# A change to a kernel

A Trainium2 kernel in raw Bass. Each change is traced through the code before it is run; then its result is given, and at the end why.

## The inputs

From the reference program:

~~~python
kernel_name = 'mk_xattn_ffn_d1_seqx_r4_3d2392'
~~~

The reference program's inputs, by name, type and shape:

~~~text
x: float32 [32, 128, 1024]
ctx_4096: float32 [32, 128, 1024]
L0_xattn_Wq: float32 [512, 128]
L0_xattn_Wkv: float32 [1024, 128]
L0_xattn_Wout: float32 [128, 512]
L0_xattn_b_out: float32 [128]
L0_xattn_g: float32 [1, 128, 1]
L0_ffn_A: float32 [64, 16, 1024]
L0_ffn_B: float32 [64, 1024, 16]
L0_ffn_Wr: float32 [64, 1024]
~~~

## The kernel

This version passes the check below. Parts that the changes do not touch are left out, as marked.

~~~python
from contextlib import ExitStack
import concourse.bass as bass
from concourse import mybir
F32 = mybir.dt.float32
F32R = mybir.dt.float32r
ALU = mybir.AluOpType
ACT = mybir.ActivationFunctionType
X = mybir.AxisListType.X
P = 128
BANK = 512
BATCHES, N = 32, 1024
HEADS, DH = 8, 64
HD = HEADS * DH
CH = HD // P
NCH = N // P
EXPERTS, RANK, TOPK = 64, 16, 16
# ... lines 17 to 21 left out
def wait_for(eng, sem, value):
    if isinstance(value, int) and value <= 0:
        return
    eng.wait_ge(sem, value)
def per_row(col, groups, width):
    return col.unsqueeze(2).broadcast_to([col.shape[0], groups, width])
def split_products(pe, out, stat_hi, stat_lo, mov_hi, mov_lo, first, last):
# ... lines 29 to 138 stand in the diff
        ctx_lo = sb("ctx_lo", [P, 2, N], F32R)
        xn = sb("xn", [P, N])
        xn_hi = sb("xn_hi", [P, 2, N], F32R)
        xn_lo = sb("xn_lo", [P, 2, N], F32R)
        cT_hi = sb("cT_hi", [P, NCH, P], F32R)
        cT_lo = sb("cT_lo", [P, NCH, P], F32R)
        ek = sb("ek", [P, 2, CH, N])
        eq = sb("eq", [P, 2, NCH, HD])
        kT = sb("kT", [P, 2, 2, HD])
        kT_hi = sb("kT_hi", [P, 2, 2, HD], F32R)
        kT_lo = sb("kT_lo", [P, 2, 2, HD], F32R)
        q_hi = sb("qh", [P, 2, N], F32R)
        q_lo = sb("ql", [P, 2, N], F32R)
        t_hi = sb("t_hi", [P, HD], F32R)
        t_lo = sb("t_lo", [P, HD], F32R)
        m_full = sb("m_full", [P, CH, P])
        m_hi = sb("m_hi", [P, CH, P], F32R)
        m_lo = sb("m_lo", [P, CH, P], F32R)
        o_sb = sb("o_sb", [P, 2, N])
        k_min = sb("k_min", [P, 2, CH])
        k_sum = sb("k_sum", [P, 2, CH])
        k_inv = sb("k_inv", [P, CH])
        q_max = sb("q_max", [P, 4, 2 * HEADS])
        q_sum = sb("q_sum", [P, 4, 2 * HEADS])
        q_inv = sb("q_inv", [P, 4, 2 * HEADS])
        stats = sb("stats", [P, 2, 6])
        mv = sb("mv", [P, 2])
# ... lines 166 to 171 stand in the diff
        k_made, c_turned, q_made = sem("k_made"), sem("c_turned"), sem("q_made")
        kT_turned, q_turned = sem("kT_turned"), sem("q_turned")
        t_part, m_made, o_part = sem("t_part"), sem("m_made"), sem("o_part")
        k_min_ready, q_max_ready, q_shifted = sem("k_min_ready"), sem("q_max_ready"), sem("q_shifted")
# ... lines 176 to 191 left out
        def slot(job):
            return ps[:, RING.index(job) % SLOTS]
        def flat(job):
            return slot(job).rearrange("p a b -> p (a b)")
        acc = ps[:, SLOTS]
# ... lines 197 to 212 left out
        def each_step(eng, step):
            for s in range(FIRST_STEP, FULL_FROM):
# ... lines 215 to 220 left out
        STAGES = ("X", "K", "Q", "C", "KT", "M", "QT", "O")
        block = ctx.enter_context(nc.Block())
        @block.sync
        def _(sp):
            def load_context(b, p):
                wait_for(sp, ctx_lo_ready, b - 1)
                wait_for(sp, c_turned, b - 1)
                sp.dma_start(ctx_sb[:, p, :], context[b]).then_inc(ctx_loaded[p], 16)
            def load_x(b, p):
                wait_for(sp, xn_ready, b - 1)
                sp.dma_start(x_sb[:, p, :], x[b]).then_inc(x_loaded[p], 16)
# ... lines 232 to 243 stand in the diff
        @block.gpsimd
        def _(pool):
            def rstd_x(b):
                pool.wait_ge(veps_ready, b + 1)
                wait_for(pool, xn_ready, b)
                pool.tensor_tensor(rstd[:, :], veps[:, :], w["minus_half"][:, :], ALU.pow).then_inc(rstd_ready, 1)
            def context_hi(b, p):
                pool.wait_ge(ctx_loaded[p], 8 * (b - p) + 16)
                wait_for(pool, k_made, CH * (b - 1))
                pool.tensor_tensor(ctx_hi[:, p, :], ctx_sb[:, p, :], w["one"][:, 0:1].broadcast_to([P, N]),
                                   ALU.mult).then_inc(ctx_hi_ready, 1)
            def context_lo(b, p):
                pool.wait_ge(ctx_hi_ready, b + 1)
                pool.tensor_tensor(ctx_lo[:, p, :], ctx_sb[:, p, :], ctx_hi[:, p, :].bitcast(F32),
                                   ALU.subtract).then_inc(ctx_lo_ready, 1)
            def x_lo(b, p):
                wait_for(pool, q_made, 4 * (b - 1))
                pool.wait_ge(xn_hi_ready, b + 1)
                pool.tensor_tensor(xn_lo[:, p, :], xn[:, :], xn_hi[:, p, :].bitcast(F32),
                                   ALU.subtract).then_inc(xn_lo_ready, 1)
            def norm_queries(b, p, i):
                pool.wait_ge(q_inv_ready, 4 * b + i + 1)
                v = eq[:, p, 2 * i:2 * i + 2, :].rearrange("p n (h d) -> p (n h) d", d=DH)
                pool.tensor_tensor(v, v, per_row(q_inv[:, i, :], 2 * HEADS, DH), ALU.mult).then_inc(q_normed, 1)
            def keys_lo(b, i):
                pool.wait_ge(kT_hi_ready, 4 * b + i + 1)
                pool.tensor_tensor(kT_lo[:, i % 2, :, :], kT[:, i % 2, :, :], kT_hi[:, i % 2, :, :].bitcast(F32),
                                   ALU.subtract).then_inc(kT_lo_ready, 1)
            def step(s, par, edge):
                X_, K, Q, C, KT, M, QT, O = (on(k, s, edge) for k in STAGES)
# ... lines 274 to 285 left out
                if Q:
                    norm_queries(s, par, 1)
                if X_:
                    x_lo(s + 1, 1 - par)
                if Q:
                    norm_queries(s, par, 2)
            each_step(pool, step)
        @block.scalar
        def _(act):
            def keys_copy(b, i):
                act.wait_ge(kT_turned, 4 * b + i + 1)
                wait_for(act, kT_lo_ready, 4 * b + i - 1)
                act.copy(kT[:, i % 2, :, :], slot(f"KT{i}")).then_inc(kT_copied, 1)
            def keys_hi(b, i):
                act.wait_ge(kT_copied, 4 * b + i + 1)
                wait_for(act, t_part, 4 * b + i - 1)
                act.copy(kT_hi[:, i % 2, :, :], kT[:, i % 2, :, :]).then_inc(kT_hi_ready, 1)
            def query_hi(b, j):
                act.wait_ge(q_turned, 4 * b + j + 1)
                wait_for(act, o_part, 4 * b + j - 1)
                act.copy(q_hi[:, j % 2, :], flat(f"QT{j}")).then_inc(q_hi_ready, 1)
# ... lines 307 to 310 left out
            def exp_keys(b, p, i):
                act.wait_ge(k_min_ready, 4 * b + i + 1)
                act.activation(ek[:, p, i, :], flat(f"K{i}"), ACT.Exp, bias=k_min[:, p, i:i + 1], scale=-1.0,
# ... lines 314 to 319 stand in the diff
                               scale=1.0).then_inc(o_copied, 1)
            def weighted_hi(b):
                act.wait_ge(t_part, 4 * b + 4)
                wait_for(act, m_made, b)
                act.copy(t_hi[:, :], acc[:, 0]).then_inc(t_hi_ready, 1)
            def folded_hi(b):
                act.wait_ge(m_scaled, 2 * b + 2)
                wait_for(act, o_part, 4 * b)
                act.copy(m_hi[:, :, :], m_full[:, :, :]).then_inc(m_hi_ready, 1)
            def norm_x(b, p):
                act.wait_ge(shift_ready, b + 1)
                wait_for(act, xn_lo_ready, b)
                act.activation(xn[:, :], x_sb[:, p, :], ACT.Identity, bias=shift[:, 0:1],
                               scale=rstd[:, 0:1]).then_inc(xn_ready, 1)
            def x_hi(b, p):
                act.wait_ge(xn_ready, b + 1)
                wait_for(act, q_made, 4 * (b - 1))
                act.copy(xn_hi[:, p, :], xn[:, :]).then_inc(xn_hi_ready, 1)
            def context_turned_hi(b):
                act.wait_ge(c_turned, b + 1)
                wait_for(act, t_part, 4 * b)
# ... lines 341 to 346 stand in the diff
                if O:
                    output(s - 2, par)
                if KT:
# ... lines 350 to 387 left out
                    exp_keys(s, par, 3)
                if C:
                    context_turned_hi(s)
# ... lines 391 to 396 stand in the diff
                                  ALU.subtract).then_inc(q_lo_ready, 1)
            def max_queries(b, i):
                dve.wait_ge(q_made, 4 * b + i + 1)
                src = flat(f"Q{i}").rearrange("p (g d) -> p g d", d=DH)
                dve.tensor_reduce(q_max[:, i, :], src, X, ALU.max).then_inc(q_max_ready, 1)
            def shift_queries(b, p, i):
                dve.wait_ge(q_max_ready, 4 * b + i + 1)
                src = flat(f"Q{i}").rearrange("p (g d) -> p g d", d=DH)
                dst = eq[:, p, 2 * i:2 * i + 2, :].rearrange("p n (h d) -> p (n h) d", d=DH)
                dve.tensor_tensor(dst, src, per_row(q_max[:, i, :], 2 * HEADS, DH),
                                  ALU.subtract).then_inc(q_shifted, 1)
            def sum_queries(b, p, i):
                dve.wait_ge(q_exp, 4 * b + i + 1)
                v = eq[:, p, 2 * i:2 * i + 2, :].rearrange("p n (h d) -> p (n h) d", d=DH)
                dve.tensor_reduce(q_sum[:, i, :], v, X, ALU.add).then_inc(q_summed, 1)
# ... lines 412 to 415 left out
            def min_keys(b, p, i):
                dve.wait_ge(k_made, 4 * b + i + 1)
                dve.tensor_reduce(k_min[:, p, i:i + 1], flat(f"K{i}"), X, ALU.min).then_inc(k_min_ready, 1)
# ... lines 419 to 427 left out
            def shift_x(b):
                dve.wait_ge(rstd_ready, b + 1)
                wait_for(dve, xn_ready, b)
                dve.scalar_tensor_tensor(out=shift[:, :], in0=mv[:, 0:1], scalar=-1.0, in1=rstd[:, :],
                                         op0=ALU.mult, op1=ALU.mult).then_inc(shift_ready, 1)
            def scale_m(b, p):
# ... lines 434 to 438 left out
                made = flat("M0").rearrange("p (j h c) -> p j h c", j=CH, h=2)
                for h in range(2):
                    r = slice(h * DH, (h + 1) * DH)
                    dve.scalar_tensor_tensor(out=m_full[r, :, :], in0=made[r, :, h, :], scalar=DH ** -0.5,
                                             in1=per_row(k_inv[r, :], CH, P), op0=ALU.mult,
                                             op1=ALU.mult).then_inc(m_scaled, 1)
            def weighted_lo(b):
                dve.wait_ge(t_hi_ready, b + 1)
                dve.tensor_tensor(t_lo[:, :], acc[:, 0], t_hi[:, :].bitcast(F32), ALU.subtract).then_inc(t_lo_ready, 1)
            def folded_lo(b):
                dve.wait_ge(m_hi_ready, b + 1)
                dve.tensor_tensor(m_lo[:, :, :], m_full[:, :, :], m_hi[:, :, :].bitcast(F32),
                                  ALU.subtract).then_inc(m_lo_ready, 1)
            def context_turned_lo(b):
                dve.wait_ge(cT_hi_ready, b + 1)
                dve.tensor_tensor(cT_lo[:, :, :].rearrange("p a b -> p (a b)"), flat("C0"),
                                  cT_hi[:, :, :].rearrange("p a b -> p (a b)").bitcast(F32),
# ... lines 456 to 461 stand in the diff
                    invert_sums(s - 1, 2)
                if Q:
                    shift_queries(s, par, 0)
# ... lines 465 to 515 left out
                    sum_queries(s, par, 2)
                if C:
                    context_turned_lo(s)
# ... lines 519 to 524 stand in the diff
                    pe.wait_ge(ctx_lo_ready, s + 1)
# ... lines 526 to 532 stand in the diff
                wait_slot(pe, f"Q{i}", s, edge)
                if i == 0:
                    pe.wait_ge(xn_lo_ready, s + 1)
                out = slot(f"Q{i}")
# ... lines 537 to 543 stand in the diff
                pe.wait_ge(q_normed, 4 * (s - 1) + 4)
                out = flat(f"QT{j}")
                for n in range(NCH):
                    last = pe.transpose(out[:, n * P:(n + 1) * P], eq[:, 1 - par, n, j * P:(j + 1) * P], ident[:, :])
                last.then_inc(q_turned, 1)
            def turn_keys(s, par, i, edge):
# ... lines 550 to 552 left out
                for n in range(2):
                    for j in range(CH):
                        c = (2 * i + n) * P
                        last = pe.transpose(out[:, n, j * P:(j + 1) * P], ek[:, 1 - par, j, c:c + P], ident[:, :])
                last.then_inc(kT_turned, 1)
            def turn_context(s, par, edge):
# ... lines 559 to 561 left out
                for n in range(NCH):
                    last = pe.transpose(out[:, n * P:(n + 1) * P], ctx_sb[:, par, n * P:(n + 1) * P], ident[:, :])
                last.then_inc(c_turned, 1)
            def add_output(b, j):
# ... lines 566 to 569 left out
                for n in range(2):
                    c = slice(n * BANK, (n + 1) * BANK)
                    last = split_products(pe, acc[:, n], m_hi[:, j, :], m_lo[:, j, :], q_hi[:, j % 2, c],
                                          q_lo[:, j % 2, c], j == 0, j == CH - 1)
                last.then_inc(o_part, 1)
# ... lines 575 to 580 stand in the diff
                    last = split_products(pe, acc[:, 0], cT_hi[:, 2 * i + n, :], cT_lo[:, 2 * i + n, :],
                                          kT_hi[:, i % 2, n, :], kT_lo[:, i % 2, n, :],
                                          i == 0 and n == 0, i == CH - 1 and n == 1)
                last.then_inc(t_part, 1)
            def fold(s, edge):
                wait_slot(pe, "M0", s, edge)
                pe.wait_ge(t_lo_ready, s - 1 + 1)
# ... lines 588 to 597 stand in the diff
                    queries(s, par, 0, edge)
                if O:
                    add_output(s - 2, 3)
# ... lines 601 to 644 left out
GROUPS = ((0, EXPERTS + 2 * P), (EXPERTS + 2 * P, EXPERTS + 5 * P), (EXPERTS + 5 * P, EXPERTS + 8 * P))
A_JOBS = 1 + KCH
WEIGHT_JOBS = A_JOBS + KCH
def expert_mix(nc, ident, ps, w, x, o_dram, A, B, Wr, out):
    with ExitStack() as ctx:
        def sb(name, shape, dt=F32):
            return ctx.enter_context(nc.sbuf_tensor(name, shape, dt))
        def sem(name):
            return ctx.enter_context(nc.semaphore(name))
        ra = [sb(f"w_ra_{part}", [P, NCH, EXPERTS + KR], F32R) for part in ("hi", "lo")]
        wb = [sb(f"w_b_{part}", [P, KCH, N], F32R) for part in ("hi", "lo")]
        (ra_hi, ra_lo), (b_hi, b_lo) = ra, wb
        b_rows = sb("b_rows", [P, 2, NCH, P])
# ... lines 658 to 685 left out
        RAW = len(raw)
# ... lines 687 to 701 left out
        OT = YT = XT = ps[:, 0]
        HT = ps[:, 1, 0]
        H = [ps[:, 2, 0], ps[:, 2, 1], ps[:, 1, 1]]
        R = ps[:, 3]
        flat = "p a b -> p (a b)"
        def weight_slot(n):
            pair = ((2, 3, 1) if n < A_JOBS else (3, 0, 1))[n % 3]
            width = EXPERTS if n == 0 else P
            return ps[:, pair].rearrange("p a (b c) -> p (a b) c", c=P)[:, :, 0:width]
# ... lines 711 to 716 left out
        def weight_jobs(t, place):
            return {(-1, "o"): range(0, 4), (-1, "y"): range(4, 7), (-1, "x"): range(7, A_JOBS),
                    (0, "scores"): range(A_JOBS, WEIGHT_JOBS)}.get((t, place), ()) if isinstance(t, int) else ()
        def order_rows(eng, op, m):
# ... lines 721 to 724 left out
            op(b_rows[:, m % 2, :, :].rearrange("p j (k r) -> p k j r", k=8),
# ... lines 726 to 734 left out
        block = ctx.enter_context(nc.Block())
        @block.sync
        def _(sp):
            def load(b, p):
                wait_for(sp, o_turned, b - 1)
                sp.dma_start(o_sb[:, p, :], o_dram[b]).then_inc(o_loaded[p], 16)
                wait_for(sp, x2_ready, b - 1)
                sp.dma_start(x_sb[:, p, :], x[b]).then_inc(x_loaded[p], 16)
            def load_weights():
                a_v = A.rearrange("k r d -> (k r) d")
                for n in range(WEIGHT_JOBS):
                    before = n - RAW
                    if 0 <= before < A_JOBS:
                        sp.wait_ge(w_turned, before + 1)
                    elif before >= A_JOBS:
                        m = before - A_JOBS
                        sp.wait_ge(b_ordered[m % 2], m // 2 + 1)
                    if n == 0:
                        dst, src = raw[0][0:EXPERTS, :], Wr
                    elif n < A_JOBS:
                        dst, src = raw[n % RAW], a_v[(n - 1) * P:n * P, :]
                    else:
                        m = n - A_JOBS
                        dst = raw[n % RAW].rearrange("p (k m) -> p k m", k=8)
                        src = B[m * 8:(m + 1) * 8].rearrange("k (p j) r -> p k (j r)", j=NCH)
                    sp.dma_start(dst, src).then_inc(raw_loaded[n % RAW], 16)
                for i in range(2):
                    sp.wait_ge(b_ordered[i], KCH // 2)
            def step(t, par, mix, ahead, rest_):
                if ahead and (not isinstance(t, int) or t + 2 < BATCHES):
                    load(t + 2, par)
                if rest_:
                    sp.wait_ge(added, t)
                    sp.dma_start(out[t - 1], out_sb[:, :]).then_inc(stored, 16)
            load(0, 0)
            load_weights()
            for t in (-1, 0, 1, 2):
                step(t, t % 2, t >= 0, True, t >= 1)
            with sp.Fori(0, (BATCHES - 4) // 2 - 1) as i:
                for k in range(2):
                    step(2 * i + 3 + k, (3 + k) % 2, True, True, True)
            for t in range(BATCHES - 3, BATCHES + 1):
                step(t, t % 2, True, t < BATCHES - 1, True)
            sp.wait_ge(stored, 16 * BATCHES)
        @block.gpsimd
        def _(pool):
            def step(t, par, mix, ahead, rest_):
                if ahead:
                    b = t + 1
                    pool.wait_ge(var_ready, b + 1)
                    wait_for(pool, y_ready, b)
                    pool.tensor_tensor(rstd_c[:, :], var_c[:, :], w["minus_half"][:, 0:1].broadcast_to([P, NCH]),
                                       ALU.pow).then_inc(rstd_c_ready, 1)
                    pool.wait_ge(veps_ready, b + 1)
                    wait_for(pool, xn_ready, b)
                    pool.tensor_tensor(rstd[:, :], veps[:, :], w["minus_half"][:, :], ALU.pow).then_inc(rstd_ready, 1)
            each_step(pool, step)
        @block.scalar
        def _(act):
            def weights(t, place):
                for n in weight_jobs(t, place):
                    m = n - A_JOBS
                    if m >= 0 and m % 2 == 0 and m + 2 < KCH:
                        order_rows(act, act.copy, m + 2)
                    act.wait_ge(w_turned, n + 1)
                    act.copy(weight_part(0, n), weight_slot(n)).then_inc(w_hi_ready, 1)
            def turned_hidden(t, half):
                act.wait_ge(h_turned, 2 * t + half + 1)
                wait_for(act, r_made, t)
                dst = hT_hi[:, half * 4:half * 4 + 4, :].rearrange(flat)
                act.copy(dst, HT).then_inc(h_hi_ready, 1)
            def step(t, par, mix, ahead, rest_):
                b = t + 1
                if isinstance(t, int) and t == 0:
                    order_rows(act, act.copy, 0)
                weights(t, "scores")
                if mix:
                    act.wait_ge(neg_top_ready, t + 1)
                    wait_for(act, gate_step, 3 * t)
                    act.activation(e_all[:, :], score[:, :], ACT.Exp, bias=neg_top[:, 0:1],
                                   scale=1.0).then_inc(e_all_ready, 1)
                if ahead:
# ... lines 817 to 819 left out
                if mix:
                    act.wait_ge(top_step, 2 * t + 2)
                    wait_for(act, gate_step, 3 * t)
                    act.activation(e_rest[:, :], rest[:, 1, :], ACT.Exp, bias=neg_top[:, 0:1],
                                   scale=1.0).then_inc(e_rest_ready, 1)
                weights(t, "o")
                if ahead:
                    act.wait_ge(shift_ready, b + 1)
                    act.wait_ge(y_turned, b + 1)
                    act.activation(work[:, :], x2[:, 1 - par, :], ACT.Identity, bias=shift[:, 0:1],
                                   scale=rstd[:, 0:1]).then_inc(xn_ready, 1)
                weights(t, "y")
                if mix:
                    turned_hidden(t, 0)
                if ahead:
                    act.wait_ge(x_turned, b + 1)
                    wait_for(act, h_made, 3 * b)
                    act.copy(xT_hi[:, :, :].rearrange(flat), XT.rearrange(flat)).then_inc(x_hi_ready, 1)
                weights(t, "x")
                if mix:
                    turned_hidden(t, 1)
            each_step(act, step)
        @block.vector
        def _(dve):
            def weights(t, place):
                for n in weight_jobs(t, place):
                    m = n - A_JOBS
                    if m >= 0 and m % 2 == 1 and m + 2 < KCH:
                        order_rows(dve, dve.tensor_copy, m + 2)
                    dve.wait_ge(w_hi_ready, n + 1)
                    dve.tensor_tensor(weight_part(1, n), weight_slot(n), weight_part(0, n).bitcast(F32),
                                      ALU.subtract).then_inc(w_lo_ready, 1)
            def gate_hidden(t, g):
                dve.wait_ge(h_made, 3 * t + g + 1)
                if g == 0:
                    dve.wait_ge(gates_ready, t + 1)
                wait_for(dve, h_turned, 2 * t - 1 if g == 0 else 2 * t)
                lo, hi = (max(c - EXPERTS, 0) for c in GROUPS[g])
                k0, k1 = lo // RANK, hi // RANK
                c0 = EXPERTS if g == 0 else 0
                dve.tensor_tensor(hg[:, lo:hi].rearrange("p (k r) -> p k r", r=RANK),
                                  H[g][:, c0:c0 + hi - lo].rearrange("p (k r) -> p k r", r=RANK),
                                  per_row(gate[:, k0:k1], k1 - k0, RANK), ALU.mult).then_inc(h_gated, 1)
            def turned_hidden(t, half):
                dve.wait_ge(h_hi_ready, 2 * t + half + 1)
                c = slice(half * 4, half * 4 + 4)
                dve.tensor_tensor(hT_lo[:, c, :].rearrange(flat), HT, hT_hi[:, c, :].rearrange(flat).bitcast(F32),
                                  ALU.subtract).then_inc(h_lo_ready, 1)
            def top_scores(t):
# ... lines 869 to 875 left out
                dve.tensor_scalar(neg_top[:, :], top[:, 0, 0:1], -1.0, None, ALU.mult).then_inc(neg_top_ready, 1)
# ... lines 877 to 881 left out
            def gates(t):
                dve.wait_ge(e_all_ready, t + 1)
                dve.wait_ge(e_rest_ready, t + 1)
                dve.tensor_tensor(gate_raw[:, :], e_all[:, :], e_rest[:, :], ALU.subtract).then_inc(gate_step, 1)
                dve.wait_ge(gate_step, 3 * t + 1)
                dve.tensor_reduce(gate_sum[:, :], gate_raw[:, :], X, ALU.add).then_inc(gate_step, 1)
# ... lines 888 to 890 left out
                dve.tensor_scalar(gate[:, :], gate_raw[:, :], gate_inv[:, 0:1], MIX_SCALE, ALU.mult,
                                  ALU.mult).then_inc(gates_ready, 1)
            def step(t, par, mix, ahead, rest_):
                b, p = t + 1, 1 - par
                if isinstance(t, int) and t == 0:
                    order_rows(dve, dve.tensor_copy, 1)
                weights(t, "scores")
                if mix:
                    top_scores(t)
                if ahead:
                    dve.wait_ge(squared, b + 1)
                    dve.tensor_reduce(var_c[:, :], work[:, :].rearrange("p (n c) -> p n c", c=P), X,
                                      ALU.add).then_inc(var_sum, 1)
                    dve.wait_ge(var_sum, b + 1)
                    dve.tensor_scalar(var_c[:, :], var_c[:, :], 1.0 / P, EPS, ALU.mult, ALU.add).then_inc(var_ready, 1)
                if mix:
                    gates(t)
                if ahead:
                    dve.wait_ge(rstd_c_ready, b + 1)
                    dve.tensor_tensor(work[:, :].rearrange("p (n c) -> p n c", c=P),
                                      OT.rearrange("p a (b c) -> p (a b) c", c=P), per_row(rstd_c[:, :], NCH, P),
                                      ALU.mult).then_inc(y_ready, 1)
                if mix:
                    gate_hidden(t, 0)
                weights(t, "o")
# ... lines 916 to 919 left out
                if ahead:
# ... lines 921 to 923 left out
                    wait_for(dve, added, b - 1)
                    dve.scalar_tensor_tensor(out=x2[:, p, :], in0=YT.rearrange(flat), scalar=w["g"][:, 0:1],
                                             in1=x_sb[:, p, :], op0=ALU.mult, op1=ALU.add).then_inc(x2_ready, 1)
# ... lines 927 to 932 stand in the diff
                    dve.tensor_scalar(veps[:, :], mv[:, 1:2], EPS, None, ALU.add).then_inc(veps_ready, 1)
                    dve.wait_ge(rstd_ready, b + 1)
                    dve.scalar_tensor_tensor(out=shift[:, :], in0=mv[:, 0:1], scalar=-1.0, in1=rstd[:, :],
# ... lines 936 to 942 stand in the diff
                    dve.wait_ge(x_hi_ready, b + 1)
                    dve.tensor_tensor(xT_lo[:, :, :].rearrange(flat), XT.rearrange(flat),
                                      xT_hi[:, :, :].rearrange(flat).bitcast(F32), ALU.subtract).then_inc(x_lo_ready, 1)
                weights(t, "x")
                if mix:
                    turned_hidden(t, 1)
            each_step(dve, step)
        @block.tensor
        def _(pe):
            def turn(dst, src, done):
                for n in range(src.shape[1] // P):
                    last = pe.transpose(dst[:, n * P:(n + 1) * P], src[:, n * P:(n + 1) * P], ident[:, :])
                last.then_inc(done, 1)
            def weights(t, place):
                for n in weight_jobs(t, place):
                    m = n - A_JOBS
                    if m >= 0:
                        pe.wait_ge(b_ordered[m % 2], m // 2 + 1)
                    else:
                        pe.wait_ge(raw_loaded[n % RAW], 16 * (n // RAW + 1))
                    if n >= 3:
                        pe.wait_ge(w_lo_ready, n - 2)
                    rows = slice(0, EXPERTS if n == 0 else P)
                    for j in range(NCH):
                        src = b_rows[:, m % 2, j, :] if m >= 0 else raw[n % RAW][rows, j * P:(j + 1) * P]
                        last = pe.transpose(weight_slot(n)[:, j, :], src, ident[rows, rows])
                    last.then_inc(w_turned, 1)
            def hidden(g, chunks):
                c0, c1 = GROUPS[g]
                for n in chunks:
                    last = split_products(pe, H[g][:, 0:c1 - c0], xT_hi[:, n, :], xT_lo[:, n, :],
                                          ra_hi[:, n, c0:c1], ra_lo[:, n, c0:c1], n == 0, n == NCH - 1)
                return last
            def result(chunks):
                for q in chunks:
                    for d in range(2):
                        last = split_products(pe, R[:, d], hT_hi[:, q, :], hT_lo[:, q, :],
                                              b_hi[:, q, d * BANK:(d + 1) * BANK],
                                              b_lo[:, q, d * BANK:(d + 1) * BANK], q == 0, q == KCH - 1)
                return last
            def step(t, par, mix, ahead, rest_):
                b, p = t + 1, 1 - par
                if mix:
                    if isinstance(t, int) and t == 0:
# ... lines 987 to 990 left out
                weights(t, "scores")
                if isinstance(t, int) and t == 0:
                    pe.wait_ge(w_lo_ready, WEIGHT_JOBS)
                if ahead:
                    pe.wait_ge(o_loaded[p], 8 * (b - p) + 16)
                    if not mix:
                        wait_for(pe, x_lo_ready, b)
                    turn(OT.rearrange(flat), o_sb[:, p, :], o_turned)
                weights(t, "o")
# ... lines 1000 to 1002 left out
                if mix:
                    wait_for(pe, h_gated, 3 * (t - 1) + 2)
                    hidden(1, range(NCH // 2))
                if ahead:
                    pe.wait_ge(y_ready, b + 1)
                    turn(YT.rearrange(flat), work[:, :], y_turned)
                weights(t, "y")
                if mix:
# ... lines 1011 to 1020 left out
                if ahead:
# ... lines 1022 to 1024 left out
                weights(t, "x")
                if mix:
# ... lines 1027 to 1030 left out
def xattn_ffn(nc, x, context, Wq, Wkv, Wout, b_out, g, A, B, Wr, out):
    o_dram = nc.dram_tensor("attention_out", (BATCHES, P, N), F32).ap()
    with ExitStack() as ctx:
        def sb(name, shape, dt=F32):
            return ctx.enter_context(nc.sbuf_tensor(name, shape, dt))
        ps = ctx.enter_context(nc.psum_tensor("ps", [P, 4, 2, BANK], F32))
# ... lines 1037 to 1048 stand in the diff
def kernel(**inputs):
    import numpy as _np
    import concourse.bacc as _bacc
    from concourse import mybir as _mybir
# ... lines 1053 to 1055 left out
    for name in _INS:
        a = _np.ascontiguousarray(inputs[name])
        arrays[f"in_{name}"] = a
        args.append(nc.dram_tensor(f"in_{name}", a.shape, _mybir.dt.from_np(a.dtype), kind="ExternalInput").ap())
# ... lines 1060 to 1063 left out
~~~

## The check

Each version is built for the chip and then run in the instruction-level simulator with its race detector on. The run must end, and the outputs must be finite and agree with the reference within bounds. A version can fail by a data race, a semaphore race, a deadlock, NaN or inf, wrong values, a read of memory that it has not written, or a refusal by the build. The simulator fills memory that was never written with NaN and refuses most reads of bytes that still belong to an earlier tile.

## Change 1, to the kernel above

~~~diff
--- before.py
+++ after.py
@@ -29,110 +29,21 @@
     pe.matmul(out, stat_hi, mov_hi, start=first, stop=False)
     pe.matmul(out, stat_hi, mov_lo, start=False, stop=False)
     return pe.matmul(out, stat_lo, mov_hi, start=False, stop=last)
-def attention_weights(nc, ident, ps, w, Wq, Wkv, Wout, b_out, g):
-    with ExitStack() as ctx:
-        def sb(name, shape, dt=F32):
-            return ctx.enter_context(nc.sbuf_tensor(name, shape, dt))
-        def sem(name):
-            return ctx.enter_context(nc.semaphore(name))
-        wq_raw = sb("wq_raw", [P, CH, P])
-        wk_raw = sb("wk_raw", [P, CH, P])
-        wv_raw = sb("wv_raw", [P, CH, P])
-        wo_raw = sb("wo_raw", [P, HD])
-        b_rows = sb("bias_rows", [P, P])
-        b_col = sb("b_col", [P, 1])
-        b_mean = sb("b_mean", [P, 1])
-        wo_sum = sb("wo_sum", [P, CH])
-        wo_mean = sb("wo_mean", [P, CH])
-        wo_pairs = sb("wo_pairs", [P, CH, 2, P])
-        weights_loaded = sem("weights_loaded")
-        ident_zeroed = sem("ident_zeroed")
-        ident_ready = sem("ident_ready")
-        turned = sem("turned")
-        wo_step = sem("wo_step")
-        b_step = sem("b_step")
-        wo_centred = sem("wo_centred")
-        hi_ready = sem("hi_ready")
-        lo_ready = sem("lo_ready")
-        folded = sem("folded")
-        qT, kT, oT, z = ps[:, 0, 0], ps[:, 0, 1], ps[:, 1, 0], ps[:, 2]
-        block = ctx.enter_context(nc.Block())
-        @block.sync
-        def _(sp):
-            for dst, src in ((wq_raw[:, :, :], Wq.rearrange("(j p) c -> p j c", p=P)),
-                             (wk_raw[:, :, :], Wkv[0:HD, :].rearrange("(j p) c -> p j c", p=P)),
-                             (wv_raw[:, :, :], Wkv[HD:2 * HD, :].rearrange("(j p) c -> p j c", p=P)),
-                             (wo_raw[:, :], Wout),
-                             (b_rows[:, :], b_out.rearrange("(a c) -> a c", a=1).broadcast_to([P, P])),
-                             (b_col[:, :], b_out.rearrange("(c a) -> c a", a=1)),
-                             (w["g"][:, :], g.rearrange("a c b -> (a c) b"))):
-                sp.dma_start(dst, src).then_inc(weights_loaded, 16)
-        @block.gpsimd
-        def _(pool):
-            pool.memset(w["minus_half"][:, :], -0.5)
-            pool.memset(w["one"][:, :], 1.0)
-            pool.memset(ident[:, :], 0.0).then_inc(ident_zeroed, 1)
-            pool.wait_ge(ident_zeroed, 1)
-            pool.affine_select(out=ident[:, :], in_=ident[:, :], compare_op=ALU.not_equal, fill=1.0,
-                               base=0, pattern=[[-1, P]], channel_multiplier=1).then_inc(ident_ready, 1)
-        @block.tensor
-        def _(pe):
-            pe.wait_ge(weights_loaded, 7 * 16)
-            pe.wait_ge(ident_ready, 1)
-            for j in range(CH):
-                pe.transpose(qT[:, j * P:(j + 1) * P], wq_raw[:, j, :], ident[:, :])
-            for j in range(CH):
-                pe.transpose(kT[:, j * P:(j + 1) * P], wk_raw[:, j, :], ident[:, :])
-            for j in range(CH):
-                last = pe.transpose(oT[:, j * P:(j + 1) * P], wo_raw[:, j * P:(j + 1) * P], ident[:, :])
-            last.then_inc(turned, 1)
-            pe.wait_ge(wo_centred, 2)
-            for j in range(CH):
-                last = pe.matmul(z[:, j // 2, (j % 2) * 2 * P:(j % 2 + 1) * 2 * P], wv_raw[:, j, :],
-                                 wo_pairs[:, j, :, :], start=True, stop=True)
-            last.then_inc(folded, 1)
-        @block.vector
-        def _(dve):
-            dve.memset(wo_pairs[:, :, :, :], 0.0).then_inc(wo_step, 1)
-            dve.wait_ge(weights_loaded, 7 * 16)
-            dve.reduce_sum(b_mean[:, :], b_rows[:, :], axis=X).then_inc(b_step, 1)
-            dve.wait_ge(b_step, 1)
-            dve.tensor_scalar(b_mean[:, :], b_mean[:, :], 1.0 / P, None, ALU.mult).then_inc(b_step, 1)
-            dve.wait_ge(b_step, 2)
-            dve.tensor_tensor(w["bias"][:, :], b_col[:, :], b_mean[:, :], ALU.subtract)
-            dve.wait_ge(turned, 1)
-            oT3 = oT.rearrange("p (j c) -> p j c", j=CH)
-            dve.reduce_sum(wo_sum[:, :], oT3, axis=X).then_inc(wo_step, 1)
-            dve.wait_ge(wo_step, 2)
-            dve.tensor_scalar(wo_mean[:, :], wo_sum[:, :], 1.0 / P, None, ALU.mult).then_inc(wo_step, 1)
-            dve.wait_ge(wo_step, 3)
-            for h in range(2):
-                r = slice(h * DH, (h + 1) * DH)
-                dve.tensor_tensor(wo_pairs[r, :, h, :], oT3[r, :, :], per_row(wo_mean[r, :], CH, P),
-                                  ALU.subtract).then_inc(wo_centred, 1)
-            dve.tensor_copy(w["q_hi"][:, :], qT).then_inc(hi_ready, 1)
-            dve.tensor_scalar(w["k_hi"][:, :], kT, -1.0, None, ALU.mult).then_inc(hi_ready, 1)
-            dve.wait_ge(hi_ready, 2)
-            dve.tensor_tensor(w["q_lo"][:, :], qT, w["q_hi"][:, :].bitcast(F32), ALU.subtract)
-            dve.scalar_tensor_tensor(out=w["k_lo"][:, :], in0=kT, scalar=-1.0, in1=w["k_hi"][:, :].bitcast(F32),
-                                     op0=ALU.mult, op1=ALU.subtract)
-            dve.wait_ge(folded, 1)
-            z2 = ps[:, 2].rearrange("p a b -> p (a b)")
-            dve.tensor_copy(w["z_hi"][:, :], z2).then_inc(hi_ready, 1)
-            dve.wait_ge(hi_ready, 3)
-            dve.tensor_tensor(w["z_lo"][:, :], z2, w["z_hi"][:, :].bitcast(F32), ALU.subtract)
 RING = ["KT0", "Q0", "KT1", "K0", "KT2", "Q1", "KT3", "K1", "Q2",
         "QT0", "K2", "M0", "QT1", "Q3", "QT2", "K3", "QT3", "C0"]
 SLOTS = 3
 DELAY = {"X": -1, "K": 0, "C": 0, "Q": 0, "KT": 1, "M": 1, "QT": 1, "O": 2}
 PER_BATCH = {"K": 4, "C": 1, "Q": 4, "KT": 4, "M": 1, "QT": 4}
 FIRST_STEP, FULL_FROM, FULL_TO, STEPS = -1, 4, BATCHES - 2, BATCHES + 2
-def attention(nc, ident, ps, w, x, context, o_dram):
+def attention(nc, ident, ps, w, x, context, Wq, Wkv, Wout, b_out, g, o_dram):
     with ExitStack() as ctx:
         def sb(name, shape, dt=F32):
             return ctx.enter_context(nc.sbuf_tensor(name, shape, dt))
         def sem(name):
             return ctx.enter_context(nc.semaphore(name))
+        wq_hi, wq_lo = sb("wq_hi", [P, HD], F32R), sb("wq_lo", [P, HD], F32R)
+        wk_hi, wk_lo = sb("wk_hi", [P, HD], F32R), sb("wk_lo", [P, HD], F32R)
+        z_hi, z_lo = sb("z_hi", [P, 2 * HD], F32R), sb("z_lo", [P, 2 * HD], F32R)
         x_sb = sb("x_sb", [P, 2, N])
         ctx_sb = sb("ctx_sb", [P, 2, N])
         ctx_hi = sb("ctx_hi", [P, 2, N], F32R)
@@ -166,6 +77,17 @@
         veps = sb("veps", [P, 1])
         rstd = sb("rstd", [P, 1])
         shift = sb("shift", [P, 1])
+        wq_raw, wk_raw, wv_raw = (ek[:, 1, i, 0:HD].rearrange("p (j c) -> p j c", j=CH) for i in range(3))
+        wo_raw, b_rows = ek[:, 1, 0, HD:2 * HD], ek[:, 1, 1, HD:HD + P]
+        wo_pairs = ek[:, 1, 3, :].rearrange("p (j h c) -> p j h c", j=CH, h=2)
+        b_col, b_mean = sb("b_col", [P, 1]), sb("b_mean", [P, 1])
+        wo_sum, wo_mean = sb("wo_sum", [P, CH]), sb("wo_mean", [P, CH])
+        wqT, wkT, woT, z_sum = ps[:, 0, 0], ps[:, 0, 1], ps[:, 2, 0], ps[:, 3].rearrange("p a b -> p (a b)")
+        ident_zeroed, ident_ready, pairs_zeroed = sem("ident_zeroed"), sem("ident_ready"), sem("pairs_zeroed")
+        qk_loaded, rest_loaded, qk_turned, wo_turned = sem("qk_loaded"), sem("rest_loaded"), sem("qk_turned"), sem("wo_turned")
+        wo_step, b_step, wo_centred = sem("wo_step"), sem("b_step"), sem("wo_centred")
+        qk_hi_ready, qk_lo_ready = sem("qk_hi_ready"), sem("qk_lo_ready")
+        z_folded, z_hi_ready, z_lo_ready = sem("z_folded"), sem("z_hi_ready"), sem("z_lo_ready")
         ctx_loaded = [sem(f"ctx_loaded{i}") for i in range(2)]
         x_loaded = [sem(f"x_loaded{i}") for i in range(2)]
         o_stored = [sem(f"o_stored{i}") for i in range(2)]
@@ -232,12 +154,20 @@
             def step(s, par, edge):
                 if not edge or 0 <= s + 1 < BATCHES:
                     load_context(s + 1, 1 - par)
+                if edge and s == FIRST_STEP:
+                    for dst, src in ((wo_raw, Wout), (b_col[:, :], b_out.rearrange("(c a) -> c a", a=1)),
+                                     (b_rows, b_out.rearrange("(a c) -> a c", a=1).broadcast_to([P, P])),
+                                     (wv_raw, Wkv[HD:2 * HD, :].rearrange("(j p) c -> p j c", p=P)),
+                                     (w["g"][:, :], g.rearrange("a c b -> (a c) b"))):
+                        sp.dma_start(dst, src).then_inc(rest_loaded, 16)
                 if not edge or 0 <= s + 2 < BATCHES:
                     load_x(s + 2, par)
                 if on("O", s, edge):
                     sp.wait_ge(o_copied, s - 2 + 1)
                     sp.dma_start(o_dram[s - 2], o_sb[:, par, :]).then_inc(o_stored[par], 16)
             load_x(0, 0)
+            sp.dma_start(wq_raw, Wq.rearrange("(j p) c -> p j c", p=P)).then_inc(qk_loaded, 16)
+            sp.dma_start(wk_raw, Wkv[0:HD, :].rearrange("(j p) c -> p j c", p=P)).then_inc(qk_loaded, 16)
             each_step(sp, step)
             for sem_ in o_stored:
                 sp.wait_ge(sem_, 16 * BATCHES // 2)
@@ -314,6 +244,8 @@
                                accum_out=k_sum[:, p, i:i + 1]).then_inc(k_exp, 1)
             def output(b, p):
                 act.wait_ge(o_part, 4 * b + 4)
+                if isinstance(b, int) and b == 0:
+                    act.wait_ge(b_step, 3)
                 if not isinstance(b, int) or b >= 2:
                     act.wait_ge(o_stored[p], 8 * (b - p))
                 act.activation(o_sb[:, p, :], acc_flat, ACT.Identity, bias=w["bias"][:, 0:1],
@@ -341,6 +273,9 @@
                 act.copy(cT_hi[:, :, :].rearrange("p a b -> p (a b)"), flat("C0")).then_inc(cT_hi_ready, 1)
             def step(s, par, edge):
                 X_, K, Q, C, KT, M, QT, O = (on(k, s, edge) for k in STAGES)
+                if edge and s == 1:
+                    act.wait_ge(z_folded, 1)
+                    act.copy(z_hi[:, :], z_sum).then_inc(z_hi_ready, 1)
                 if KT:
                     keys_copy(s - 1, 0)
                     keys_hi(s - 1, 0)
@@ -391,6 +326,30 @@
             each_step(act, step)
         @block.vector
         def _(dve):
+            def weights():
+                dve.wait_ge(qk_turned, 1)
+                dve.tensor_copy(wq_hi[:, :], wqT).then_inc(qk_hi_ready, 1)
+                dve.tensor_scalar(wk_hi[:, :], wkT, -1.0, None, ALU.mult).then_inc(qk_hi_ready, 1)
+                dve.wait_ge(qk_hi_ready, 2)
+                dve.tensor_tensor(wq_lo[:, :], wqT, wq_hi[:, :].bitcast(F32), ALU.subtract).then_inc(qk_lo_ready, 1)
+                dve.scalar_tensor_tensor(out=wk_lo[:, :], in0=wkT, scalar=-1.0, in1=wk_hi[:, :].bitcast(F32),
+                                         op0=ALU.mult, op1=ALU.subtract).then_inc(qk_lo_ready, 1)
+                dve.wait_ge(wo_turned, 1)
+                woT3 = woT.rearrange("p (j c) -> p j c", j=CH)
+                dve.reduce_sum(wo_sum[:, :], woT3, axis=X).then_inc(wo_step, 1)
+                dve.reduce_sum(b_mean[:, :], b_rows, axis=X).then_inc(b_step, 1)
+                dve.wait_ge(wo_step, 1)
+                dve.tensor_scalar(wo_mean[:, :], wo_sum[:, :], 1.0 / P, None, ALU.mult).then_inc(wo_step, 1)
+                dve.wait_ge(b_step, 1)
+                dve.tensor_scalar(b_mean[:, :], b_mean[:, :], 1.0 / P, None, ALU.mult).then_inc(b_step, 1)
+                dve.wait_ge(wo_step, 2)
+                dve.wait_ge(pairs_zeroed, 1)
+                for h in range(2):
+                    r = slice(h * DH, (h + 1) * DH)
+                    dve.tensor_tensor(wo_pairs[r, :, h, :], woT3[r, :, :], per_row(wo_mean[r, :], CH, P),
+                                      ALU.subtract).then_inc(wo_centred, 1)
+                dve.wait_ge(b_step, 2)
+                dve.tensor_tensor(w["bias"][:, :], b_col[:, :], b_mean[:, :], ALU.subtract).then_inc(b_step, 1)
             def query_lo(b, j):
                 dve.wait_ge(q_hi_ready, 4 * b + j + 1)
                 dve.tensor_tensor(q_lo[:, j % 2, :], flat(f"QT{j}"), q_hi[:, j % 2, :].bitcast(F32),
@@ -456,6 +415,11 @@
                                   ALU.subtract).then_inc(cT_lo_ready, 1)
             def step(s, par, edge):
                 X_, K, Q, C, KT, M, QT, O = (on(k, s, edge) for k in STAGES)
+                if edge and s == 0:
+                    weights()
+                if edge and s == 1:
+                    dve.wait_ge(z_hi_ready, 1)
+                    dve.tensor_tensor(z_lo[:, :], z_sum, z_hi[:, :].bitcast(F32), ALU.subtract).then_inc(z_lo_ready, 1)
                 if Q:
                     max_queries(s, 0)
                 if KT:
@@ -519,6 +483,24 @@
             each_step(dve, step)
         @block.tensor
         def _(pe):
+            def turn_weights():
+                pe.wait_ge(ident_ready, 1)
+                pe.wait_ge(qk_loaded, 2 * 16)
+                for dst, src in ((wqT, wq_raw), (wkT, wk_raw)):
+                    for j in range(CH):
+                        last = pe.transpose(dst[:, j * P:(j + 1) * P], src[:, j, :], ident[:, :])
+                last.then_inc(qk_turned, 1)
+                pe.wait_ge(rest_loaded, 5 * 16)
+                for j in range(CH):
+                    last = pe.transpose(woT[:, j * P:(j + 1) * P], wo_raw[:, j * P:(j + 1) * P], ident[:, :])
+                last.then_inc(wo_turned, 1)
+                pe.wait_ge(qk_lo_ready, 2)
+                pe.wait_ge(wo_centred, 2)
+            def fold_weights():
+                for j in range(CH):
+                    last = pe.matmul(z_sum[:, j * 2 * P:(j + 1) * 2 * P], wv_raw[:, j, :], wo_pairs[:, j, :, :],
+                                     start=True, stop=True)
+                last.then_inc(z_folded, 1)
             def keys(s, par, i, edge):
                 wait_slot(pe, f"K{i}", s, edge)
                 if i == 0:
@@ -526,7 +508,7 @@
                 out = slot(f"K{i}")
                 for n in range(2):
                     c = slice(n * BANK, (n + 1) * BANK)
-                    last = split_products(pe, out[:, n], w["k_hi"][:, i * P:(i + 1) * P], w["k_lo"][:, i * P:(i + 1) * P],
+                    last = split_products(pe, out[:, n], wk_hi[:, i * P:(i + 1) * P], wk_lo[:, i * P:(i + 1) * P],
                                           ctx_hi[:, par, c], ctx_lo[:, par, c], True, True)
                 last.then_inc(k_made, 1)
             def queries(s, par, i, edge):
@@ -537,7 +519,7 @@
                 for n in range(2):
                     c = slice((2 * i + n) * P, (2 * i + n + 1) * P)
                     last = split_products(pe, out[:, n], xn_hi[:, par, c], xn_lo[:, par, c],
-                                          w["q_hi"][:, :], w["q_lo"][:, :], True, True)
+                                          wq_hi[:, :], wq_lo[:, :], True, True)
                 last.then_inc(q_made, 1)
             def turn_query(s, par, j, edge):
                 wait_slot(pe, f"QT{j}", s, edge)
@@ -575,6 +557,8 @@
             def add_weighted(b, i):
                 pe.wait_ge(kT_lo_ready, 4 * b + i + 1)
                 if i == 0:
+                    if isinstance(b, int) and b == 0:
+                        pe.wait_ge(z_lo_ready, 1)
                     pe.wait_ge(cT_lo_ready, b + 1)
                     wait_for(pe, o_copied, b)
                 for n in range(2):
@@ -588,10 +572,14 @@
                 for j in range(CH):
                     out = flat("M0")[:, 2 * j * P:2 * (j + 1) * P]
                     c, z = slice(j * P, (j + 1) * P), slice(2 * j * P, 2 * (j + 1) * P)
-                    last = split_products(pe, out, t_hi[:, c], t_lo[:, c], w["z_hi"][:, z], w["z_lo"][:, z], True, True)
+                    last = split_products(pe, out, t_hi[:, c], t_lo[:, c], z_hi[:, z], z_lo[:, z], True, True)
                 last.then_inc(m_made, 1)
             def step(s, par, edge):
                 X_, K, Q, C, KT, M, QT, O = (on(k, s, edge) for k in STAGES)
+                if edge and s == 0:
+                    turn_weights()
+                if edge and s == 1:
+                    fold_weights()
                 if KT:
                     turn_keys(s, par, 0, edge)
                 if Q:
@@ -927,6 +915,9 @@
                     dve.wait_ge(x2_ready, b + 1)
                     for h in range(2):
                         dve.bn_stats(stats[:, h, :], x2[:, p, h * BANK:(h + 1) * BANK]).then_inc(x2_stats, 1)
+                if mix:
+                    gate_hidden(t, 1)
+                if ahead:
                     dve.drain()
                     dve.bn_aggr(mv[:, :], stats[:, :, :]).then_inc(x2_mean, 1)
                     dve.wait_ge(x2_mean, b + 1)
@@ -936,7 +927,6 @@
                                              op0=ALU.mult, op1=ALU.mult).then_inc(shift_ready, 1)
                 weights(t, "y")
                 if mix:
-                    gate_hidden(t, 1)
                     turned_hidden(t, 0)
                     gate_hidden(t, 2)
                 if ahead:
@@ -1037,12 +1027,7 @@
         ident = sb("ident", [P, P])
         w = {"g": sb("g_col", [P, 1]), "bias": sb("bias_col", [P, 1]), "minus_half": sb("minus_half", [P, 1]),
              "one": sb("one", [P, 1])}
-        with ExitStack() as first:
-            for name, width in (("q", HD), ("k", HD), ("z", 2 * HD)):
-                for part in ("hi", "lo"):
-                    w[f"{name}_{part}"] = first.enter_context(nc.sbuf_tensor(f"w_{name}_{part}", [P, width], F32R))
-            attention_weights(nc, ident, ps, w, Wq, Wkv, Wout, b_out, g)
-            attention(nc, ident, ps, w, x, context, o_dram)
+        attention(nc, ident, ps, w, x, context, Wq, Wkv, Wout, b_out, g, o_dram)
         expert_mix(nc, ident, ps, w, x, o_dram, A, B, Wr, out)
 _INS = ["x", "ctx_4096", "L0_xattn_Wq", "L0_xattn_Wkv", "L0_xattn_Wout", "L0_xattn_b_out", "L0_xattn_g",
         "L0_ffn_A", "L0_ffn_B", "L0_ffn_Wr"]
~~~

### Trace

1. The hunks, in order.
- Lines 29-138: `attention_weights` goes, with its own block, buffers and semaphores. `attention` takes the raw weights and gains `wq_hi` to `z_lo`.
- Line 166: views `wq_raw`, `wk_raw`, `wv_raw`, `wo_raw`, `b_rows`, `wo_pairs` over `ek[:, 1]`; small columns; PSUM views `wqT`, `wkT`, `woT`, `z_sum`; 15 semaphores, among them `ident_zeroed`, `ident_ready`, `pairs_zeroed`.
- Line 232, sync queue: two weight loads on `qk_loaded`, five on `rest_loaded`.
- Lines 314 and 341, scalar: a wait on `b_step`, and a copy to `z_hi`.
- Lines 391 and 456, vector: `weights()` at step 0 and `z_lo` at step 1.
- Lines 519-588, tensor: `turn_weights`, `fold_weights`, renamed operands, a wait on `z_lo_ready`.
- Lines 927 and 936: `gate_hidden(t, 1)` moves ahead of the drain.
- Line 1037: the old call goes and `attention` gets a longer argument list.

2. What the removed block wrote, and who writes it now. `w["g"]` comes from `sp.dma_start` on `rest_loaded`. `w["bias"]` comes from `weights()`. The remaining writers were on gpsimd: `pool.memset(w["minus_half"][:, :], -0.5)`, `pool.memset(w["one"][:, :], 1.0)`, `pool.memset(ident[:, :], 0.0)` and the `affine_select`. No added line anywhere in the diff contains `memset` or `affine_select`, and `xattn_ffn` only allocates these tiles.

3. Could a gpsimd hunk be hidden by the omissions? The sync hunk starts at old 232, new 154, an offset of -78. It adds 8 lines, so the offset becomes -70. The next hunk starts at old 314, new 244, which is again -70. Old line 244 is `@block.gpsimd`, and the gpsimd body lies wholly between those two hunks. It is therefore unchanged, its left-out lines 274 to 285 included.

4. Could an unchanged left-out line raise the new semaphores? `ident_ready` and `pairs_zeroed` were not names within the old `attention`. They were locals of another function or did not exist, so an executed old line could not use them. The old code passed while running each step. Hence nothing increments `ident_ready`, `ident_zeroed` or `pairs_zeroed`.

5. Tensor queue. At `edge and s == 0`, `turn_weights()` begins with `pe.wait_ge(ident_ready, 1)`. The value stays 0. No transpose is issued, `qk_turned` stays 0, and DVE stops in `weights()` at `dve.wait_ge(qk_turned, 1)`. Even past that, `dve.wait_ge(pairs_zeroed, 1)` would never be met. This hang is certain if the run gets that far.

6. Does another fault come earlier? Step -1 runs on all engines before that wait matters. `rstd_x(0)` waits `veps_ready >= 1`, whose producer comes from x statistics and depends on no weight. `wait_for(pool, xn_ready, 0)` returns at once. It then executes `pool.tensor_tensor(rstd[:, :], veps[:, :], w["minus_half"][:, :], ALU.pow)`. `minus_half` was never written, so that operand is the fill value, NaN.

7. The second such read: `context_hi(0, 0)` waits `ctx_loaded[0] >= 16`, which `load_context(0, 0)` supplies at s = -1. `wait_for(pool, k_made, -4)` returns at once. It multiplies by `w["one"][:, 0:1].broadcast_to([P, N])`, also never written. The step bodies that place these calls on gpsimd are left out. However, K of batch 0 at step 0 needs `ctx_lo_ready >= 1`, and X for batch 0 has delay -1, so neither read depends on PE's output. Both are reachable while PE sits at `ident_ready`.

8. Is `minus_half` perhaps filled by a DMA? The sync list has seven weight destinations: `wq_raw`, `wk_raw`, `wo_raw`, `b_col`, `b_rows`, `wv_raw`, `w["g"]`. Neither constant is there, nor is `ident`.

9. Overlay of raw weights on `ek[:, 1]`. Batch 0 keys write `ek[:, 0]`. Batch 1 writes `ek[:, 1]` after `K` of step 1, which PE issues after `fold_weights()`. PE matmuls complete in program order, so `k_made` at batch 1 implies that the fold has read `wv_raw` and `wo_pairs`. `b_rows` at `ek[:, 1, 1, 512:640]` is read by DVE in step 0, before its step 1 work. Byte ranges do not meet: `wo_raw` is 512:1024 of row 0, and `wo_pairs` is all of row 3. That closes on the PE order and `k_min_ready`.

10. PSUM. `wqT` and `wkT` take slot 0, `woT` slot 2, and `z_sum` slot 3, the accumulator. `pe.wait_ge(qk_lo_ready, 2)` and `pe.wait_ge(wo_centred, 2)` free slots 0 and 2 before ring use. `z_sum` is read for `z_lo` before `add_weighted(0, 0)`, by `pe.wait_ge(z_lo_ready, 1)`. Each matmul of `fold_weights` is 256 columns wide, so two fill a bank; `start=True` overwrites its own columns, and nothing accumulates later.

11. The moved `gate_hidden(t, 1)` waits `h_made >= 3t + 2` before `weights(t, "y")`. PE issues `hidden(1, range(NCH // 2))` before its YT turn. Where the second half is issued lies in left-out lines, so this point stays open and carries no verdict.

12. Ranking. Two faults hold on every schedule: constants read with no writer, and waits with no increment. The gpsimd reads in the batch 0 prologue need only the x and context loads plus DVE statistics, and come before the engines run dry. The stalled `ident_ready` wait shows only once all queues have stopped. The forecast is failure by a read of never-written SBUF, seen as NaN in `rstd` or `ctx_hi`, with the hang behind it if the simulator runs on.

Verdict before the run: it reads memory that it has not written, or goes out of bounds (chance of passing: 2 in 100).

### Result

The version read memory that it had not written, or went out of bounds.

~~~text
RuntimeError: Attempt to read data for sbuf tensor one (id: 10) accessed memory that's uninitialized
~~~

## Trying a fix

Step 7 found this fault: the message's tensor `one` (id 10) is the operand of `context_hi`, left without a writer by the removed block. Steps 2 to 6 name the companions, `minus_half`, `ident` and the unraised `ident_ready` and `pairs_zeroed`; GpSimd should supply them all.

~~~diff
--- before.py
+++ after.py
@@ -174,4 +174,11 @@
         @block.gpsimd
         def _(pool):
+            pool.memset(w["minus_half"][:, :], -0.5).then_inc(ident_zeroed, 1)
+            pool.memset(w["one"][:, :], 1.0).then_inc(ident_zeroed, 1)
+            pool.memset(ident[:, :], 0.0).then_inc(ident_zeroed, 1)
+            pool.memset(wo_pairs[:, :, :, :], 0.0).then_inc(pairs_zeroed, 1)
+            pool.wait_ge(ident_zeroed, 3)
+            pool.affine_select(out=ident[:, :], in_=ident[:, :], compare_op=ALU.not_equal, fill=1.0,
+                               base=0, pattern=[[-1, P]], channel_multiplier=1).then_inc(ident_ready, 1)
             def rstd_x(b):
                 pool.wait_ge(veps_ready, b + 1)
~~~

The three counted memsets land before `pool.wait_ge(ident_zeroed, 3)` passes, so every later GpSimd read of `one` and `minus_half` is ordered. `ident_ready` and `pairs_zeroed` each reach 1, the value awaited, and no DMA writes row 3 of `ek[:, 1]`. No buffer is added. The remaining risk is a second fault in left-out lines, chiefly around the moved `gate_hidden(t, 1)`, whose producer on the tensor queue is not printed. Chance of passing: 88 in 100.

The patched version passed the check.

The pass confirms that writing the constants and raising `ident_ready` and `pairs_zeroed` is enough. The patch cures the fault: one wait orders the three counted memsets ahead of the GpSimd readers and of `affine_select`, and no part of the change is given up. No other printed place needs mending. The moved `gate_hidden(t, 1)` passed along with the rest, but no run tested that hunk alone; the patched version was not run on a chip.

## Why change 1 failed

The rule that decides the case is the simulator's: it refuses most reads of SBUF bytes that nothing has written, that of a `pool.tensor_tensor` operand included. Before the change, the deleted block wrote these constants ahead of `attention`, so the constant operands of `rstd_x` and `context_hi` were filled before either was called.

A chip would be harmed too (not run): `ctx_hi` would be scaled by whatever SBUF held. By the code, `pe.wait_ge(ident_ready, 1)` has no increment, so the tensor queue would also hang.

The trace in hindsight. The forecast before the change was right. Step 2, with the line-offset count in step 3, decided it. Step 2 is false in "The remaining writers were on gpsimd": the deleted block also held `dve.memset(wo_pairs[:, :, :, :], 0.0)` on the vector engine, likewise without a replacement. Recounted and correct: 15 semaphores, seven DMA destinations, offset -70, `k_made` bound -4.

Steps 6 and 7 rested on left-out step bodies and on the unprinted producer of `veps_ready`; the run met step 7's read before step 6's. Step 12's "seen as NaN in `rstd` or `ctx_hi`" is not how the fault showed: the simulator refused the read itself, so no NaN result was reported. The second fault, the waits with no increment, is closed in the patched version, which raises both semaphores. Step 11's doubt about `gate_hidden(t, 1)` was not settled by the failure, but the patched version keeps the move and passed.

To carry over. When a setup block is deleted and its work moved into another block, list every tile it wrote and every semaphore it raised, on every engine, and find, for each that is still read or awaited, a new writer ordered before the first reader, or an increment that does not itself depend on the wait. Check in the same way that every wait and every view the change adds has its increment and its writer.
